# A change to a kernel

A Trainium2 kernel in Tile. Each change is traced through the code before it is run; then its result is given, and at the end why.

## The inputs

From the reference program:

~~~python
kernel_name = 'mk_decoder_postln_d2_seqx_r4_9e67c5'
~~~

The reference program's inputs, by name, type and shape:

~~~text
x: float32 [16, 128, 256]
ctx_1024: float32 [16, 128, 256]
fside_BxSxS2_0: float32 [16, 128, 128]
mask_SxS2_ik0: int32 [128, 128]
L0_attn_gate_norm_w: float32 [256]
L0_attn_gate_w: float32 [8, 256]
L0_attn_shared_gate_w: float32 [1024, 256]
L0_attn_shared_down_w: float32 [256, 512]
L0_attn_expert_gate_w: float32 [8, 1024, 256]
L0_attn_expert_down_w: float32 [8, 256, 512]
L0_xattn_Wq: float32 [256, 256]
L0_xattn_bq: float32 [256]
L0_xattn_Wk: float32 [256, 256]
L0_xattn_bk: float32 [256]
L0_xattn_Wv: float32 [256, 256]
L0_xattn_bv: float32 [256]
L0_xattn_Wo: float32 [256, 256]
L0_xattn_bo: float32 [256]
L0_xattn_distance_scaling: float32 []
L0_ffn_kernel: float32 [256, 256]
L0_ffn_bias: float32 [256]
L0_ffn_a: float32 [256, 16]
L0_ffn_b: float32 [16, 256]
L1_attn_norm_w: float32 [256]
L1_attn_in_proj_w: float32 [256, 1288]
L1_attn_conv_w: float32 [768, 4]
L1_attn_conv_b: float32 [768]
L1_attn_dt_bias: float32 [8]
L1_attn_A_log: float32 [8]
L1_attn_D: float32 [8]
L1_attn_ssm_norm_w: float32 [512]
L1_attn_out_proj_w: float32 [512, 256]
L1_attn_scorer_w1: float32 [256, 64]
L1_attn_scorer_w2: float32 [64, 1]
L1_attn_summ_w: float32 [256, 64]
L1_attn_q_w: float32 [256, 64]
L1_attn_k_w: float32 [64, 64]
L1_attn_v_w: float32 [64, 256]
L1_attn_gate_w: float32 [512, 256]
L1_xattn_W_q: float32 [256, 1024]
L1_xattn_W_k: float32 [256, 1024]
L1_xattn_W_v: float32 [256, 1024]
L1_xattn_W_o: float32 [1024, 256]
L1_ffn_gate_w: float32 [8, 256]
L1_ffn_w_gate: float32 [8, 1024, 256]
L1_ffn_w_up: float32 [8, 1024, 256]
L1_ffn_w_down: float32 [8, 256, 1024]
~~~

## The kernel

This version passes the check below. Parts that the changes do not touch are left out, as marked.

~~~python
from contextlib import ExitStack
from types import SimpleNamespace
import concourse.bass as bass
import concourse.tile as tile
from concourse import mybir
from concourse.masks import make_identity
F32 = mybir.dt.float32
F16 = mybir.dt.float16
BF16 = mybir.dt.bfloat16
I32 = mybir.dt.int32
U32 = mybir.dt.uint32
AF = mybir.ActivationFunctionType
ALU = mybir.AluOpType
AX = mybir.AxisListType
PSUM = bass.MemoryType.PSUM
DRAM = bass.MemoryType.DRAM
P = 128
NB = 16
D = 256
KD = D // P
MAGIC = 12582912.0
class Kernel:
    def __init__(self, tc, ins, ctx):
        self.tc, self.nc, self.ins = tc, tc.nc, ins
        nc = self.nc
        self.const = ctx.enter_context(tc.tile_pool(name="const", bufs=1))
        self.x = [self.new(self.const, [P, D], F32, f"x{b}") for b in range(NB)]
        self.ident = self.new(self.const, [P, P], F32, "ident")
        make_identity(nc, self.ident)
        self.identb = self.new(self.const, [P, P], BF16, "identb")
        nc.vector.tensor_copy(self.identb, self.ident)
        self.ones = self.new(self.const, [P, P], F32, "ones")
        nc.vector.memset(self.ones, 1.0)
        self.upper = self.new(self.const, [P, P], F32, "upper")
        nc.gpsimd.affine_select(
            out=self.upper, in_=self.ones, compare_op=ALU.is_ge, fill=0.0, base=0,
            pattern=[[1, P]], channel_multiplier=-1,
        )
        self.lower = self.new(self.const, [P, P], F32, "lower")
        nc.gpsimd.affine_select(
            out=self.lower, in_=self.ones, compare_op=ALU.is_gt, fill=0.0, base=0,
            pattern=[[-1, P]], channel_multiplier=1,
        )
        self.mhalf = self.new(self.const, [P, 16], F32, "mhalf")
        nc.gpsimd.memset(self.mhalf, -0.5)
        self.iota = self.new(self.const, [P, 64], F32, "iota")
        nc.gpsimd.iota(
            self.iota, pattern=[[1, 64]], base=0, channel_multiplier=0,
            allow_small_or_imprecise_dtypes=True,
        )
    def new(self, pool, shape, dtype, tag, bufs=None):
        return pool.tile(shape, dtype, name=tag, tag=tag, bufs=bufs)
    def load(self, pool, name, shape, src=None, rearr=None, **kw):
        t = self.new(pool, shape, F32, name)
        src = self.ins[name] if src is None else src
        self.nc.sync.dma_start(t, src.rearrange(rearr, **kw) if rearr else src)
        return t
    def rows(self, pool, name, n):
        t = self.new(pool, [P, n], F32, name)
        self.nc.sync.dma_start(t, self.ins[name].partition_broadcast(P))
        return t
    def rsqrt(self, pool, out, sums, scale, eps, tag):
        n = out.shape[-1]
        t = self.new(pool, [P, n], F32, tag)[: out.shape[0]]
        self.nc.gpsimd.tensor_scalar(t, sums, scale, eps, ALU.mult, ALU.add)
        self.nc.gpsimd.tensor_tensor(out, t, self.mhalf[: out.shape[0], :n], ALU.pow)
    def layernorm(self, pool, out, r):
        nc = self.nc
        st = self.new(pool, [P, 6], F32, "ln_st")
        nc.vector.bn_stats(st, r)
        mv = self.new(pool, [P, 2], F32, "ln_mv")
        nc.vector.bn_aggr(mv, st)
        rs = self.new(pool, [P, 1], F32, "ln_rs")
        self.rsqrt(pool, rs, mv[:, 1:2], 1.0, 1e-5, "ln_t")
        nc.vector.tensor_scalar(out, r, mv[:, 0:1], rs, ALU.subtract, ALU.mult)
    def transposed(self, ps, dst, tiles, tag, scale=None):
        nc = self.nc
        for k in range(dst.shape[1]):
            pt = self.new(ps, [P, 512], F32, tag)
            for i, t in enumerate(tiles):
                nc.tensor.transpose(pt[:, i * P:(i + 1) * P], t[:, k * P:(k + 1) * P], self.ident)
            n = len(tiles) * P
            if scale is not None:
                nc.vector.tensor_scalar(dst[:, k, :], pt[:, :n], scale[:, k:k + 1], None, ALU.mult)
            else:
                nc.scalar.copy(dst[:, k, :], pt[:, :n])
NE = 8
CAP = 320
FF = 512
CHUNKS = [(0, 128), (128, 128), (256, 64)]
def stage0(K, ahead):
    tc, nc = K.tc, K.nc
    x = K.x
    with ExitStack() as ctx:
        wp = ctx.enter_context(tc.tile_pool(name="s0_w", bufs=2))
        keep = ctx.enter_context(tc.tile_pool(name="s0_keep", bufs=1))
        work = ctx.enter_context(tc.tile_pool(name="s0_work", bufs=2))
        small = ctx.enter_context(tc.tile_pool(name="s0_small", bufs=4))
        dram = ctx.enter_context(tc.tile_pool(name="s0_dram", bufs=1, space=DRAM))
        ps = ctx.enter_context(tc.tile_pool(name="s0_ps", bufs=2, space=PSUM))
        for b in range(NB):
            nc.sync.dma_start(x[b], K.ins["x"][b])
        y_dram = K.new(dram, [NE * CAP, D], F32, "y_dram")
        def weights(e):
            out = []
            for name, nk, n in (("gate", 2, 2 * FF), ("down", 4, D)):
                w = K.new(wp, [P, nk, n], F32, f"w_{name}")
                nc.sync.dma_start(w, K.ins[f"w_{name}"][e].rearrange("(k p) n -> p k n", p=P))
                wf = w.rearrange("p k n -> p (k n)")
                t = K.new(wp, [P, nk * n], F32, "w_t")
                acc = K.new(small, [P, 1], F32, f"w_acc_{name}")
                nc.scalar.activation(t, wf, AF.Abs, accum_out=acc)
                tot = K.new(ps, [P, 1], F32, "ps_s")
                nc.tensor.matmul(tot, K.ones, acc, start=True, stop=True)
                mean = K.new(small, [P, 1], F32, f"w_mean_{name}")
                nc.vector.tensor_scalar(mean, tot, 1.0 / (P * nk * n), 1e-5, ALU.mult, ALU.max)
                s = K.new(small, [P, 1], F32, f"w_s_{name}")
                nc.vector.reciprocal(s, mean)
                back = K.new(small, [P, 1], F32, f"w_back_{name}")
                nc.vector.tensor_scalar(back, mean, 1.0 / 127.0, None, ALU.mult)
                q = K.new(wp, [P, nk, n], BF16, f"q_{name}")
                qf = q.rearrange("p k n -> p (k n)")
                t = K.new(wp, [P, nk * n], F32, "w_t")
                nc.vector.tensor_scalar(t, wf, s, 1.0, ALU.mult, ALU.min)
                nc.gpsimd.tensor_scalar(t, t, -1.0, MAGIC, ALU.max, ALU.add)
                nc.vector.tensor_scalar(qf, t, MAGIC, None, ALU.subtract)
                out += [q, back]
            return out
        ss = K.new(keep, [P, NB], F32, "ss")
        am = K.new(keep, [P, NB], F32, "am")
        for b in range(NB):
            junk = K.new(work, [P, D], F32, "junk")
            nc.scalar.activation(junk, x[b], AF.Square, accum_out=ss[:, b:b + 1])
            nc.vector.tensor_reduce(am[:, b:b + 1], x[b], AX.X, ALU.max, apply_absolute_value=True)
        rs_bit = K.new(keep, [P, NB], F32, "rs_bit")
        K.rsqrt(small, rs_bit, ss, 1.0 / D, 1e-8, "rs_t")
        rs_gate = K.new(keep, [P, NB], F32, "rs_gate")
        K.rsqrt(small, rs_gate, ss, 1.0 / D, 1e-6, "rs_t")
        a = K.new(keep, [P, NB], F32, "a")
        nc.vector.tensor_tensor(a, am, rs_bit, ALU.mult)
        nc.vector.tensor_scalar(a, a, 1e-5, None, ALU.max)
        sc = K.new(keep, [P, NB], F32, "sc")
        nc.vector.reciprocal(sc, a)
        nc.vector.tensor_scalar(sc, sc, 127.0, None, ALU.mult)
        xq = K.new(keep, [P, NB, D], BF16, "xq")
        for b in range(NB):
            t = K.new(work, [P, D], F32, "xq_t")
            nc.vector.tensor_scalar(t, x[b], rs_bit[:, b:b + 1], sc[:, b:b + 1], ALU.mult, ALU.mult)
            nc.vector.tensor_scalar(xq[:, b, :], t, MAGIC, MAGIC, ALU.add, ALU.subtract)
        a3 = K.new(keep, [P, NB, 3], BF16, "a3")
        rest = a
        for i in range(3):
            nc.vector.tensor_copy(a3[:, :, i], rest)
            if i < 2:
                r = K.new(small, [P, NB], F32, "a_rest")
                nc.vector.tensor_tensor(r, rest, a3[:, :, i], ALU.subtract)
                rest = r
        xT = K.new(work, [P, KD, NB * P], F32, "xT", bufs=1)
        nc.scalar.dma_start(xT, K.ins["xT"].rearrange("(k p) n -> p k n", p=P))
        gw = K.load(keep, "gate_wT", [P, KD, NE], rearr="(k p) e -> p k e", p=P)
        gn = K.load(keep, "gate_norm_w", [P, KD], rearr="(k p) -> p k", p=P)
        for k in range(KD):
            nc.vector.tensor_scalar(gw[:, k, :], gw[:, k, :], gn[:, k:k + 1], None, ALU.mult)
        lg_ps = K.new(ps, [P, NB, NE], F32, "ps_s")
        for b in range(NB):
            for k in range(KD):
                nc.tensor.matmul(
                    lg_ps[:, b, :], xT[:, k, b * P:(b + 1) * P], gw[:, k, :],
                    start=(k == 0), stop=(k == KD - 1),
                )
        W3 = [P, NB, NE]
        def over(v):
            return v.unsqueeze(2).to_broadcast(W3)
        pr = K.new(keep, W3, F32, "pr")
        nc.vector.tensor_tensor(pr, lg_ps, over(rs_gate), ALU.mult)
        softmax8(K, small, pr)
        W4 = [P, NB, NE, NE]
        before = K.new(keep, [P, NE, NE], F32, "before")
        nc.gpsimd.affine_select(
            out=before, in_=K.ones[:, :NE * NE].rearrange("p (e j) -> p e j", j=NE),
            compare_op=ALU.is_gt, fill=0.0, base=0, pattern=[[1, NE], [-1, NE]], channel_multiplier=0,
        )
        me, other = pr.unsqueeze(3).to_broadcast(W4), pr.unsqueeze(2).to_broadcast(W4)
        gt = K.new(work, W4, F32, "rank_gt", bufs=1)
        nc.vector.tensor_tensor(gt, other, me, ALU.is_gt)
        eq = K.new(work, W4, F32, "rank_eq", bufs=1)
        nc.vector.tensor_tensor(eq, other, me, ALU.is_equal)
        nc.vector.tensor_tensor(eq, eq, before.unsqueeze(1).to_broadcast(W4), ALU.mult)
        nc.vector.tensor_tensor(gt, gt, eq, ALU.add)
        rank = K.new(keep, W3, F32, "rank")
        nc.vector.tensor_reduce(rank, gt, AX.X, ALU.add)
        sel = K.new(keep, W3, F32, "sel")
        nc.vector.tensor_scalar(sel, pr, 0.0, None, ALU.is_gt)
        top = K.new(keep, W3, F32, "top")
        nc.vector.tensor_scalar(top, rank, 2.0, None, ALU.is_lt)
        nc.vector.tensor_tensor(sel, sel, top, ALU.mult)
        cum = K.new(ps, W3, F32, "ps_s")
        nc.tensor.matmul(cum, K.upper, sel, start=True, stop=False)
        for b in range(NB - 1):
            n = NB - 1 - b
            nc.tensor.matmul(
                cum[:, b + 1:, :], K.ones, sel[:, b, :].unsqueeze(1).to_broadcast([P, n, NE]),
                start=False, stop=(b == NB - 2),
            )
        pos = K.new(keep, W3, F32, "pos")
        nc.vector.tensor_copy(pos, cum)
        kept = K.new(keep, W3, F32, "kept")
        nc.vector.tensor_scalar(kept, pos, float(CAP), None, ALU.is_le)
        nc.vector.tensor_tensor(kept, kept, sel, ALU.mult)
        nc.vector.tensor_tensor(pos, pos, kept, ALU.mult)
        nc.vector.tensor_scalar(pos, pos, 1.0, None, ALU.subtract)
        wk = K.new(keep, W3, F32, "wk")
        nc.vector.tensor_tensor(wk, pr, kept, ALU.mult)
        eoff = K.new(keep, [P, NE], F32, "eoff")
        nc.gpsimd.iota(
            eoff, pattern=[[CAP, NE]], base=0, channel_multiplier=0,
            allow_small_or_imprecise_dtypes=True,
        )
        row = K.new(keep, W3, F32, "row")
        nc.vector.tensor_tensor(row, pos, eoff.unsqueeze(1).to_broadcast(W3), ALU.add)
        nc.vector.tensor_tensor(row, row, kept, ALU.mult)
        idx, wt = [], []
        for k in range(2):
            is_k = K.new(small, W3, F32, "is_k")
            nc.vector.tensor_scalar(is_k, rank, float(k), None, ALU.is_equal)
            t = K.new(small, W3, F32, "pick")
            nc.vector.tensor_tensor(t, is_k, row, ALU.mult)
            f = K.new(small, [P, NB], F32, "idx_f")
            nc.vector.tensor_reduce(f, t, AX.X, ALU.add)
            i = K.new(keep, [P, NB], U32, f"idx{k}")
            nc.vector.tensor_copy(i, f)
            t = K.new(small, W3, F32, "pick")
            nc.vector.tensor_tensor(t, is_k, wk, ALU.mult)
            w = K.new(keep, [P, NB], F32, f"wt{k}")
            nc.vector.tensor_reduce(w, t, AX.X, ALU.add)
            idx.append(i)
            wt.append(w)
        slots = K.new(keep, [P, CAP], F16, "slots")
        nc.gpsimd.iota(
            slots, pattern=[[1, CAP]], base=0, channel_multiplier=0,
            allow_small_or_imprecise_dtypes=True,
        )
        def mlp(xqT, a_col, n, w):
            qg, bg, qd, bd = w
            s1 = K.new(small, [P, 1], F32, "m_s1")[:n]
            nc.vector.tensor_scalar(s1, a_col, bg[:n], None, ALU.mult)
            pg = K.new(ps, [P, FF], F32, "ps_g")[:n]
            py = K.new(ps, [P, FF], F32, "ps_y")[:n]
            for k in range(KD):
                nc.tensor.matmul(pg, xqT[:, k, :], qg[:, k, :FF], start=(k == 0), stop=(k == KD - 1))
            for k in range(KD):
                nc.tensor.matmul(py, xqT[:, k, :], qg[:, k, FF:], start=(k == 0), stop=(k == KD - 1))
            sg = K.new(work, [P, FF], F32, "m_sg")[:n]
            nc.scalar.activation(sg, pg, AF.Silu, scale=s1)
            h = K.new(work, [P, FF], F32, "m_h")[:n]
            nc.vector.scalar_tensor_tensor(h, py, s1, sg, ALU.mult, ALU.mult)
            ss = K.new(small, [P, 1], F32, "m_ss")[:n]
            nc.scalar.activation(sg, h, AF.Square, accum_out=ss)
            am = K.new(small, [P, 1], F32, "m_am")[:n]
            nc.vector.tensor_reduce(am, h, AX.X, ALU.max, apply_absolute_value=True)
            rs = K.new(small, [P, 1], F32, "m_rs")[:n]
            K.rsqrt(small, rs, ss, 1.0 / FF, 1e-8, "m_rt")
            a2 = K.new(small, [P, 1], F32, "m_a2")[:n]
            nc.vector.tensor_scalar(a2, am, rs, 1e-5, ALU.mult, ALU.max)
            s2 = K.new(small, [P, 1], F32, "m_s2")[:n]
            nc.vector.reciprocal(s2, a2)
            nc.vector.tensor_scalar(s2, s2, 127.0, None, ALU.mult)
            s3 = K.new(small, [P, 1], F32, "m_s3")[:n]
            nc.vector.tensor_scalar(s3, a2, bd[:n], None, ALU.mult)
            nc.vector.tensor_scalar(h, h, rs, s2, ALU.mult, ALU.mult)
            hq = K.new(work, [P, FF], BF16, "m_hq")[:n]
            nc.vector.tensor_scalar(hq, h, MAGIC, MAGIC, ALU.add, ALU.subtract)
            pt = K.new(ps, [P, 4, P], BF16, "ps_t")
            for k in range(4):
                nc.tensor.transpose(pt[:, k, :n], hq[:, k * P:(k + 1) * P], K.identb[:n, :n])
            hT = K.new(work, [P, 4, P], BF16, "m_hT")
            nc.scalar.copy(hT[:, :, :n], pt[:, :, :n])
            po = K.new(ps, [P, D], F32, "ps_s")[:n]
            for k in range(4):
                nc.tensor.matmul(po, hT[:, k, :n], qd[:, k, :], start=(k == 0), stop=(k == 3))
            return po, s3
        w = weights(NE)
        ahead()
        for b in range(NB):
            pt = K.new(ps, [P, 4, P], BF16, "ps_t")
            for k in range(KD):
                nc.tensor.transpose(pt[:, k, :], xq[:, b, k * P:(k + 1) * P], K.identb)
            xqT = K.new(work, [P, KD, P], BF16, "xqT")
            nc.scalar.copy(xqT, pt[:, :KD, :])
            po, s = mlp(xqT, a[:, b:b + 1], P, w)
            nc.vector.scalar_tensor_tensor(x[b], po, s, x[b], ALU.mult, ALU.add)
        for e in range(NE):
            w = weights(e)
            hot = K.new(work, [P, NB, CAP], BF16, "hot")
            for b in range(NB):
                nc.vector.tensor_scalar(hot[:, b, :], slots, pos[:, b, e:e + 1], None, ALU.is_equal)
            xeT = K.new(work, [P, KD, CAP], BF16, "xeT")
            for k in range(KD):
                pg = K.new(ps, [P, FF], F32, "ps_g" if k else "ps_y")
                for b in range(NB):
                    nc.tensor.matmul(
                        pg[:, :CAP], xq[:, b, k * P:(k + 1) * P], hot[:, b, :],
                        start=(b == 0), stop=(b == NB - 1),
                    )
                nc.scalar.copy(xeT[:, k, :], pg[:, :CAP])
            for c0, n in CHUNKS:
                pa = K.new(ps, [P, 3], F32, "ps_s")[:n]
                for b in range(NB):
                    nc.tensor.matmul(
                        pa, hot[:, b, c0:c0 + n], a3[:, b, :], start=(b == 0), stop=(b == NB - 1),
                    )
                ae = K.new(small, [P, 1], F32, "ae")[:n]
                nc.vector.tensor_reduce(ae, pa, AX.X, ALU.add)
                po, s = mlp(xeT[:, :, c0:c0 + n], ae, n, w)
                y = K.new(work, [P, D], F32, "y")[:n]
                nc.scalar.mul(y, po, s)
                nc.sync.dma_start(y_dram[e * CAP + c0:e * CAP + c0 + n, :], y)
        for b in range(NB):
            for k in range(2):
                g = K.new(work, [P, D], F32, f"g{k}")
                nc.gpsimd.indirect_dma_start(
                    out=g[:], out_offset=None, in_=y_dram[:],
                    in_offset=bass.IndirectOffsetOnAxis(ap=idx[k][:, b:b + 1], axis=0),
                )
                nc.vector.scalar_tensor_tensor(x[b], g, wt[k][:, b:b + 1], x[b], ALU.mult, ALU.add)
            K.layernorm(small, x[b], x[b])
def softmax8(K, small, pr):
    nc = K.nc
    m = K.new(small, [P, NB], F32, "sm_m")
    nc.vector.tensor_reduce(m, pr, AX.X, ALU.max)
    nc.vector.tensor_tensor(pr, pr, m.unsqueeze(2).to_broadcast([P, NB, NE]), ALU.subtract)
    nc.scalar.activation(pr, pr, AF.Exp)
    s = K.new(small, [P, NB], F32, "sm_s")
    nc.vector.tensor_reduce(s, pr, AX.X, ALU.add)
    nc.vector.reciprocal(s, s)
    nc.vector.tensor_tensor(pr, pr, s.unsqueeze(2).to_broadcast([P, NB, NE]), ALU.mult)
NH = 16
HD = 16
def load1(K, pool):
    w = SimpleNamespace()
    w.q, w.k, w.v, w.o = (
        K.load(pool, n, [P, KD, D], rearr="(k p) n -> p k n", p=P)
        for n in ("l0x_WqT", "l0x_WkT", "l0x_WvT", "l0x_WoT")
    )
    w.bq, w.bk = (K.load(pool, n, [P, KD], rearr="(k p) -> p k", p=P) for n in ("l0x_bq", "l0x_bk"))
    w.bv, w.bo = (K.rows(pool, n, D) for n in ("l0x_bv", "l0x_bo"))
    w.dist = K.load(pool, "dist", [P, NB, P], rearr="b q k -> q b k")
    w.scale = K.rows(pool, "dist_scale", 1)
    return w
def stage1(K, w, ctxT):
    tc, nc = K.tc, K.nc
    x = K.x
    with ExitStack() as ctx:
        keep = ctx.enter_context(tc.tile_pool(name="s1_keep", bufs=1))
        grp = ctx.enter_context(tc.tile_pool(name="s1_grp", bufs=2))
        work = ctx.enter_context(tc.tile_pool(name="s1_work", bufs=2))
        small = ctx.enter_context(tc.tile_pool(name="s1_small", bufs=4))
        ps = ctx.enter_context(tc.tile_pool(name="s1_ps", bufs=2, space=PSUM))
        bias = w.dist
        tiny = K.new(keep, [P, 1], F32, "tiny")
        nc.vector.memset(tiny, 1e-9)
        nds = K.new(keep, [P, 1], F32, "nds")
        nc.vector.tensor_scalar(nds, w.scale, -1.0, None, ALU.mult)
        nc.vector.tensor_tensor(nds, nds, w.scale, ALU.min)
        for g in range(4):
            bg = bias[:, 4 * g:4 * g + 4, :]
            nc.scalar.activation(bg, bg, AF.Ln, bias=tiny)
            nc.gpsimd.tensor_scalar(bg, bg, nds, 1.0, ALU.mult, ALU.mult)
        pi = K.new(keep, [P, 1], I32, "pi")
        nc.gpsimd.iota(pi, pattern=[[0, 1]], base=0, channel_multiplier=1)
        nc.vector.tensor_scalar(pi, pi, 4, 1, ALU.logical_shift_right, ALU.bitwise_and)
        odd = K.new(keep, [P, 1], F32, "odd")
# ... lines 373 to 375 left out
        for g in range(4):
            cols = slice(g * 512, g * 512 + 512)
            xT = K.new(grp, [P, KD, 512], F32, "xT")
            K.transposed(ps, xT, x[4 * g:4 * g + 4], "ps_m")
            qT = K.new(grp, [P, KD, 512], F32, "qT")
            kT = [K.new(grp, [P, KD, 512], F32, f"kT{j}") for j in range(2)]
# ... lines 382 to 391 left out
            for b in range(4 * g, 4 * g + 4):
# ... lines 393 to 433 left out
                K.layernorm(small, x[b], r)
def attend(K, small, ps, s, scale):
    nc = K.nc
    m = K.new(small, [P, NH], F32, "at_m")
    for i in range(2):
        mine = slice(8 * i, 8 * i + 8)
# ... lines 440 to 445 left out
        pt = K.new(ps, [P, 4, P], F32, "ps_t")
# ... lines 447 to 452 left out
def load2(K, pool):
    w = SimpleNamespace()
    w.kernel = K.load(pool, "l0f_kernel", [P, KD, D], rearr="(k p) n -> p k n", p=P)
    w.aT = K.load(pool, "l0f_aT", [16, D])
    w.b = K.load(pool, "l0f_b", [16, D])
    w.bias = K.rows(pool, "l0f_bias", D)
    return w
def stage2(K, wts):
    tc, nc = K.tc, K.nc
    x = K.x
    with ExitStack() as ctx:
        work = ctx.enter_context(tc.tile_pool(name="s2_work", bufs=3))
        small = ctx.enter_context(tc.tile_pool(name="s2_small", bufs=4))
        ps = ctx.enter_context(tc.tile_pool(name="s2_ps", bufs=2, space=PSUM))
        w = wts.kernel
        am = K.new(small, [P, 1], F32, "am")
        nc.vector.tensor_reduce(am, w, AX.XY, ALU.max, apply_absolute_value=True)
# ... lines 470 to 475 left out
        scale = K.new(small, [P, 1], F32, "scale")
# ... lines 477 to 479 left out
        wf = w.rearrange("p k n -> p (k n)")
# ... lines 481 to 497 left out
SH = 8
SP = 64
DI = SH * SP
NST = 128
CONV = DI + 2 * NST
CG = CONV // P
TAPS = 4
SLOTS = 50
SUM = 64
# ... lines 507 to 521 left out
    w.gate = K.load(pool, "l1a_gate_w", [P, 2 * KD, D], rearr="(k p) n -> p k n", p=P)
    return w
def stage3(K, w):
    tc, nc = K.tc, K.nc
    with ExitStack() as ctx:
        keep = ctx.enter_context(tc.tile_pool(name="s3_keep", bufs=1))
# ... lines 528 to 539 left out
def ssm(K, w, m):
    tc, nc = K.tc, K.nc
    x = K.x
    with ExitStack() as ctx:
        grp = ctx.enter_context(tc.tile_pool(name="s3_grp", bufs=2))
        work = ctx.enter_context(tc.tile_pool(name="s3_work", bufs=2))
        small = ctx.enter_context(tc.tile_pool(name="s3_small", bufs=2))
        ps = ctx.enter_context(tc.tile_pool(name="s3_ps", bufs=2, space=PSUM))
        ss = K.new(grp, [P, NB], F32, "ss", bufs=1)
# ... lines 549 to 551 left out
        rs = K.new(grp, [P, NB], F32, "rs", bufs=1)
        K.rsqrt(small, rs, ss, 1.0 / D, 1e-5, "rs_t")
        for g in range(4):
# ... lines 555 to 579 left out
            W = [P, 4, SH]
# ... lines 581 to 679 left out
def memory(K, w, m):
    tc, nc = K.tc, K.nc
    x = K.x
    with ExitStack() as ctx:
        one = ctx.enter_context(tc.tile_pool(name="s3m_one", bufs=1))
        work = ctx.enter_context(tc.tile_pool(name="s3m_work", bufs=2))
        small = ctx.enter_context(tc.tile_pool(name="s3m_small", bufs=4))
        dram = ctx.enter_context(tc.tile_pool(name="s3m_dram", bufs=1, space=DRAM))
        ps = ctx.enter_context(tc.tile_pool(name="s3m_ps", bufs=2, space=PSUM))
# ... lines 689 to 694 left out
        row = K.new(one, [P, NB, P], F32, "row")
# ... lines 696 to 722 left out
        nc.tensor.matmul(ptot, K.ones, sums, start=True, stop=True)
# ... lines 724 to 730 left out
        iota = K.iota[:, :SLOTS]
# ... lines 732 to 752 left out
        W = [P, NB, SLOTS]
# ... lines 754 to 801 left out
HK = 64
NC = NH * HK // P
AV = [(0, 6), (6, 5), (11, 5)]
def load4(K, pool):
    w = SimpleNamespace()
    w.q, w.k, w.v = (
        K.load(pool, n, [P, KD, NH * HK], rearr="(k p) n -> p k n", p=P)
        for n in ("l1x_W_q", "l1x_W_k", "l1x_W_v")
    )
    w.o = K.load(pool, "l1x_W_o", [P, NC, D], rearr="(k p) n -> p k n", p=P)
    w.mask = K.new(pool, [P, P], I32, "mask")
    K.nc.sync.dma_start(w.mask, K.ins["mask"])
    return w
def stage4(K, w, ctxT):
    tc, nc = K.tc, K.nc
    x = K.x
    with ExitStack() as ctx:
        keep = ctx.enter_context(tc.tile_pool(name="s4_keep", bufs=1))
        grp = ctx.enter_context(tc.tile_pool(name="s4_grp", bufs=2))
        work = ctx.enter_context(tc.tile_pool(name="s4_work", bufs=2))
        small = ctx.enter_context(tc.tile_pool(name="s4_small", bufs=4))
        ps = ctx.enter_context(tc.tile_pool(name="s4_ps", bufs=2, space=PSUM))
# ... lines 824 to 827 left out
        G = 2
# ... lines 829 to 897 left out
TOK = 32
FI = 1024
def load5(K, pool, e):
    w = SimpleNamespace()
    w.gate, w.up, w.down = (
        K.load(pool, n, [P, nk, m], src=K.ins[n][e], rearr="(k p) n -> p k n", p=P)
        for n, nk, m in (("l1f_gateT", KD, FI), ("l1f_upT", KD, FI), ("l1f_downT", FI // P, D))
    )
    return w
def stage5(K, wp, ready, out):
    tc, nc = K.tc, K.nc
    x = K.x
    with ExitStack() as ctx:
        keep = ctx.enter_context(tc.tile_pool(name="s5_keep", bufs=1))
        work = ctx.enter_context(tc.tile_pool(name="s5_work", bufs=2))
        small = ctx.enter_context(tc.tile_pool(name="s5_small", bufs=4))
        ps = ctx.enter_context(tc.tile_pool(name="s5_ps", bufs=2, space=PSUM))
        gw = K.load(keep, "l1f_gate_wT", [P, KD, NE], rearr="(k p) e -> p k e", p=P)
        pa = K.new(ps, [P, NB, NE], F32, "ps_y")
# ... lines 917 to 924 left out
        pt = K.new(ps, [P, P], F32, "ps_y")
# ... lines 926 to 928 left out
        for _ in range(TOK // 8):
# ... lines 930 to 932 left out
        sel = K.new(keep, [P, P], F32, "sel")
        nc.vector.tensor_scalar(sel, left, 0.0, None, ALU.is_lt)
        cum = K.new(keep, [P, P], F32, "cum")
# ... lines 936 to 938 left out
        pt = K.new(ps, [P, P], F32, "ps_y")
        nc.tensor.transpose(pt, cum, K.ident)
        pos = K.new(keep, [P, NB, NE], F32, "pos")
        nc.vector.tensor_copy(pos.rearrange("p b e -> p (b e)"), pt)
        W = [P, NE, 4, TOK]
        xin = K.new(keep, [P, KD, NE, NB * TOK], F32, "xin")
        back = K.new(keep, [P, 4, NE, P], F32, "back")
# ... lines 946 to 1008 left out
def decoder(tc, ins, out):
    with ExitStack() as ctx:
        K = Kernel(tc, ins, ctx)
        def pool(stack, name, **kw):
            return stack.enter_context(tc.tile_pool(name=name, **{"bufs": 1, **kw}))
# ... lines 1014 to 1018 left out
                def ahead():
                    w.ctxT = K.load(shared, "ctxT", [P, KD, NB * P], rearr="(k p) n -> p k n", p=P)
                    w.one, w.two = load1(K, p12), load2(K, p12)
# ... lines 1022 to 1036 left out
    def T(a):
        return np.ascontiguousarray(np.swapaxes(a, -1, -2))
# ... lines 1039 to 1072 left out
def kernel(**inputs):
# ... lines 1074 to 1077 left out
    ins = {
        n[len("in_"):-len("_dram")]: nc.dram_tensor(n, v.shape, mybir.dt.from_np(v.dtype), kind="ExternalInput").ap()
        for n, v in arrays.items()
    }
    out = nc.dram_tensor("out_0_dram", (NB, P, D), F32, kind="ExternalOutput").ap()
# ... lines 1083 to 1087 left out
~~~

## The check

Each version is built for the chip and then run in the instruction-level simulator with its race detector on. The run must end, and the outputs must be finite and agree with the reference within bounds. A version can fail by a data race, a semaphore race, a deadlock, NaN or inf, wrong values, a read of memory that it has not written, or a refusal by the build. The simulator fills memory that was never written with NaN and refuses most reads of bytes that still belong to an earlier tile. Tile gives a tile its slot at its first write; tiles of one tag take their slots in the order in which the code first writes them, while other ready work may be reordered; a deadlock over slots is found when the kernel is built. The race detector takes semaphore waits and drains, with what follows from them, as order. Queue order serves between TensorE's matmuls and transposes, except in the row-tile case below; on another engine it does not order a compute instruction's write after an earlier compute instruction's read, whatever the distance. It also counts as data races, when nothing orders them, two engines on one PSUM bank and 32-partition quadrant, reads included; two matmuls from different row tiles of one tiling mode into one bank and quadrant; and two Pool instructions in which different Q7 cores both read or both write the same 16 partitions, the cores being counted from each operand's start partition. A wait on an engine's compute instruction covers its earlier compute instructions. Most reads of SBUF or PSUM bytes last written under another tensor's name are refused, padding included.

## Change 1, to the kernel above

~~~diff
--- before.py
+++ after.py
@@ -87,7 +87,8 @@
 NE = 8
 CAP = 320
 FF = 512
-CHUNKS = [(0, 128), (128, 128), (256, 64)]
+PAIR = 2 * CAP
+QW = D // 2 + 4
 def stage0(K, ahead):
     tc, nc = K.tc, K.nc
     x = K.x
@@ -100,38 +101,45 @@
         ps = ctx.enter_context(tc.tile_pool(name="s0_ps", bufs=2, space=PSUM))
         for b in range(NB):
             nc.sync.dma_start(x[b], K.ins["x"][b])
-        y_dram = K.new(dram, [NE * CAP, D], F32, "y_dram")
+        magic = K.new(keep, [P, 1], F32, "magic")
+        nc.vector.memset(magic, MAGIC)
+        parts = K.new(keep, [P, 2], F32, "parts")
+        nc.vector.memset(parts[:, 0:1], 1.0 / (D * 2 * FF))
+        nc.vector.memset(parts[:, 1:2], 1.0 / (D * FF))
         def weights(e):
-            out = []
-            for name, nk, n in (("gate", 2, 2 * FF), ("down", 4, D)):
-                w = K.new(wp, [P, nk, n], F32, f"w_{name}")
-                nc.sync.dma_start(w, K.ins[f"w_{name}"][e].rearrange("(k p) n -> p k n", p=P))
-                wf = w.rearrange("p k n -> p (k n)")
-                t = K.new(wp, [P, nk * n], F32, "w_t")
-                acc = K.new(small, [P, 1], F32, f"w_acc_{name}")
-                nc.scalar.activation(t, wf, AF.Abs, accum_out=acc)
-                tot = K.new(ps, [P, 1], F32, "ps_s")
-                nc.tensor.matmul(tot, K.ones, acc, start=True, stop=True)
-                mean = K.new(small, [P, 1], F32, f"w_mean_{name}")
-                nc.vector.tensor_scalar(mean, tot, 1.0 / (P * nk * n), 1e-5, ALU.mult, ALU.max)
-                s = K.new(small, [P, 1], F32, f"w_s_{name}")
-                nc.vector.reciprocal(s, mean)
-                back = K.new(small, [P, 1], F32, f"w_back_{name}")
-                nc.vector.tensor_scalar(back, mean, 1.0 / 127.0, None, ALU.mult)
-                q = K.new(wp, [P, nk, n], BF16, f"q_{name}")
-                qf = q.rearrange("p k n -> p (k n)")
-                t = K.new(wp, [P, nk * n], F32, "w_t")
-                nc.vector.tensor_scalar(t, wf, s, 1.0, ALU.mult, ALU.min)
-                nc.gpsimd.tensor_scalar(t, t, -1.0, MAGIC, ALU.max, ALU.add)
-                nc.vector.tensor_scalar(qf, t, MAGIC, None, ALU.subtract)
-                out += [q, back]
-            return out
+            w = K.new(wp, [P, 3, 4 * D], F32, "w")
+            nc.sync.dma_start(w[:, :2, :], K.ins["w_gate"][e].rearrange("(k p) n -> p k n", p=P))
+            nc.sync.dma_start(
+                w[:, 2, :].rearrange("p (k n) -> p k n", n=D), K.ins["w_down"][e].rearrange("(k p) n -> p k n", p=P),
+            )
+            wf = w.rearrange("p k n -> p (k n)")
+            gate, down = slice(0, 2 * 4 * D), slice(2 * 4 * D, 3 * 4 * D)
+            acc = K.new(small, [P, 2], F32, "w_acc")
+            q = K.new(wp, [P, 3, 4 * D], BF16, "q", bufs=5)
+            qf = q.rearrange("p k n -> p (k n)")
+            nc.scalar.activation(qf[:, gate], wf[:, gate], AF.Abs, accum_out=acc[:, 0:1])
+            nc.vector.tensor_reduce(acc[:, 1:2], wf[:, down], AX.X, ALU.add, apply_absolute_value=True)
+            tot = K.new(ps, [P, 2], F32, "ps_o")
+            nc.tensor.matmul(tot, K.ones, acc, start=True, stop=True)
+            mean = K.new(small, [P, 2], F32, "w_mean")
+            nc.vector.tensor_tensor(mean, tot, parts, ALU.mult)
+            nc.vector.tensor_scalar(mean, mean, 1e-5, None, ALU.max)
+            s = K.new(small, [P, 2], F32, "w_s")
+            nc.vector.reciprocal(s, mean)
+            back = K.new(small, [P, 2], F32, "w_back", bufs=10)
+            nc.vector.tensor_scalar(back, mean, 1.0 / 127.0, None, ALU.mult)
+            nc.scalar.activation(wf[:, gate], wf[:, gate], AF.Identity, scale=s[:, 0:1], bias=magic)
+            nc.scalar.activation(wf[:, down], wf[:, down], AF.Identity, scale=s[:, 1:2], bias=magic)
+            nc.vector.tensor_scalar(qf, wf, MAGIC, 1.0, ALU.subtract, ALU.min)
+            nc.vector.tensor_scalar(qf, qf, -1.0, None, ALU.max)
+            return q, q[:, 2, :].rearrange("p (k n) -> p k n", n=D), back
         ss = K.new(keep, [P, NB], F32, "ss")
         am = K.new(keep, [P, NB], F32, "am")
         for b in range(NB):
             junk = K.new(work, [P, D], F32, "junk")
             nc.scalar.activation(junk, x[b], AF.Square, accum_out=ss[:, b:b + 1])
             nc.vector.tensor_reduce(am[:, b:b + 1], x[b], AX.X, ALU.max, apply_absolute_value=True)
+        shared = weights(NE)
         rs_bit = K.new(keep, [P, NB], F32, "rs_bit")
         K.rsqrt(small, rs_bit, ss, 1.0 / D, 1e-8, "rs_t")
         rs_gate = K.new(keep, [P, NB], F32, "rs_gate")
@@ -142,30 +150,25 @@
         sc = K.new(keep, [P, NB], F32, "sc")
         nc.vector.reciprocal(sc, a)
         nc.vector.tensor_scalar(sc, sc, 127.0, None, ALU.mult)
-        xq = K.new(keep, [P, NB, D], BF16, "xq")
+        xq = K.new(keep, [P, NB, QW], I32, "xq")
+        nc.vector.memset(xq[:, :, D // 2:], 0)
         for b in range(NB):
             t = K.new(work, [P, D], F32, "xq_t")
             nc.vector.tensor_scalar(t, x[b], rs_bit[:, b:b + 1], sc[:, b:b + 1], ALU.mult, ALU.mult)
-            nc.vector.tensor_scalar(xq[:, b, :], t, MAGIC, MAGIC, ALU.add, ALU.subtract)
-        a3 = K.new(keep, [P, NB, 3], BF16, "a3")
-        rest = a
-        for i in range(3):
-            nc.vector.tensor_copy(a3[:, :, i], rest)
-            if i < 2:
-                r = K.new(small, [P, NB], F32, "a_rest")
-                nc.vector.tensor_tensor(r, rest, a3[:, :, i], ALU.subtract)
-                rest = r
-        xT = K.new(work, [P, KD, NB * P], F32, "xT", bufs=1)
-        nc.scalar.dma_start(xT, K.ins["xT"].rearrange("(k p) n -> p k n", p=P))
+            nc.vector.tensor_scalar(xq[:, b, :D // 2].bitcast(BF16), t, MAGIC, MAGIC, ALU.add, ALU.subtract)
+        nc.vector.tensor_copy(xq[:, :, D // 2:D // 2 + 1].bitcast(F32), a.unsqueeze(2))
         gw = K.load(keep, "gate_wT", [P, KD, NE], rearr="(k p) e -> p k e", p=P)
         gn = K.load(keep, "gate_norm_w", [P, KD], rearr="(k p) -> p k", p=P)
         for k in range(KD):
             nc.vector.tensor_scalar(gw[:, k, :], gw[:, k, :], gn[:, k:k + 1], None, ALU.mult)
-        lg_ps = K.new(ps, [P, NB, NE], F32, "ps_s")
+        lg_ps = K.new(ps, [P, NB, NE], F32, "ps_o")
         for b in range(NB):
+            if b % 4 == 0:
+                xT = K.new(work, [P, KD, 4 * P], F32, "xT")
+                nc.scalar.dma_start(xT, K.ins["xT"].rearrange("(k p) n -> p k n", p=P)[:, :, b * P:(b + 4) * P])
             for k in range(KD):
                 nc.tensor.matmul(
-                    lg_ps[:, b, :], xT[:, k, b * P:(b + 1) * P], gw[:, k, :],
+                    lg_ps[:, b, :], xT[:, k, b % 4 * P:(b % 4 + 1) * P], gw[:, k, :],
                     start=(k == 0), stop=(k == KD - 1),
                 )
         W3 = [P, NB, NE]
@@ -181,9 +184,11 @@
             compare_op=ALU.is_gt, fill=0.0, base=0, pattern=[[1, NE], [-1, NE]], channel_multiplier=0,
         )
         me, other = pr.unsqueeze(3).to_broadcast(W4), pr.unsqueeze(2).to_broadcast(W4)
-        gt = K.new(work, W4, F32, "rank_gt", bufs=1)
+        gt, eq = (
+            K.new(work, [P, 5, FF], F32, "m_h")[:, :2, :].rearrange("p a (b e j) -> p (a b) e j", e=NE, j=NE)
+            for _ in range(2)
+        )
         nc.vector.tensor_tensor(gt, other, me, ALU.is_gt)
-        eq = K.new(work, W4, F32, "rank_eq", bufs=1)
         nc.vector.tensor_tensor(eq, other, me, ALU.is_equal)
         nc.vector.tensor_tensor(eq, eq, before.unsqueeze(1).to_broadcast(W4), ALU.mult)
         nc.vector.tensor_tensor(gt, gt, eq, ALU.add)
@@ -194,31 +199,51 @@
         top = K.new(keep, W3, F32, "top")
         nc.vector.tensor_scalar(top, rank, 2.0, None, ALU.is_lt)
         nc.vector.tensor_tensor(sel, sel, top, ALU.mult)
-        cum = K.new(ps, W3, F32, "ps_s")
-        nc.tensor.matmul(cum, K.upper, sel, start=True, stop=False)
-        for b in range(NB - 1):
-            n = NB - 1 - b
-            nc.tensor.matmul(
-                cum[:, b + 1:, :], K.ones, sel[:, b, :].unsqueeze(1).to_broadcast([P, n, NE]),
-                start=False, stop=(b == NB - 2),
-            )
+        first = K.new(keep, [P, NE, NB], F32, "first")
+        nc.vector.memset(first, 1.0)
+        nc.vector.memset(first[:, :, 0:1], 0.0)
+        sel_e = sel.rearrange("p b e -> p e b")
+        sofar = K.new(keep, [P, NE, NB], F32, "sofar")
+        nc.vector.tensor_copy(sofar, sel_e)
+        run = K.new(keep, [P, NE, NB], F32, "run")
+        nc.vector.tensor_tensor_scan(
+            run.rearrange("p e b -> p (e b)"), first.rearrange("p e b -> p (e b)"),
+            sofar.rearrange("p e b -> p (e b)"), 0.0, ALU.mult, ALU.add,
+        )
+        nc.vector.tensor_tensor(run, run, sofar, ALU.subtract)
+        cum = K.new(ps, [P, NE, NB], F32, "ps_o")
+        nc.tensor.matmul(cum, K.upper, sofar, start=True, stop=False)
+        nc.tensor.matmul(cum, K.ones, run, start=False, stop=True)
         pos = K.new(keep, W3, F32, "pos")
-        nc.vector.tensor_copy(pos, cum)
+        nc.vector.tensor_copy(pos, cum.rearrange("p e b -> p b e"))
         kept = K.new(keep, W3, F32, "kept")
         nc.vector.tensor_scalar(kept, pos, float(CAP), None, ALU.is_le)
         nc.vector.tensor_tensor(kept, kept, sel, ALU.mult)
-        nc.vector.tensor_tensor(pos, pos, kept, ALU.mult)
-        nc.vector.tensor_scalar(pos, pos, 1.0, None, ALU.subtract)
         wk = K.new(keep, W3, F32, "wk")
         nc.vector.tensor_tensor(wk, pr, kept, ALU.mult)
-        eoff = K.new(keep, [P, NE], F32, "eoff")
+        at = K.new(keep, [P, NE], F32, "at")
+        jump = K.new(keep, [P, NE], F32, "jump")
+        for e in range(NE):
+            nc.vector.memset(at[:, e:e + 1], float(PAIR * (e // 2) + 2 * P * (e % 2) - 1))
+            nc.vector.memset(jump[:, e:e + 1], float(64 if e % 2 else 2 * P))
+        row = K.new(keep, W3, F32, "row")
+        nc.vector.tensor_scalar(row, pos, 2.0 * P, None, ALU.is_gt)
+        nc.vector.tensor_tensor(row, row, jump.unsqueeze(1).to_broadcast(W3), ALU.mult)
+        nc.vector.tensor_tensor(row, row, pos, ALU.add)
+        nc.vector.tensor_tensor(row, row, at.unsqueeze(1).to_broadcast(W3), ALU.add)
+        nc.vector.tensor_tensor(row, row, kept, ALU.mult)
+        away = K.new(keep, [P, NB], F32, "away")
         nc.gpsimd.iota(
-            eoff, pattern=[[CAP, NE]], base=0, channel_multiplier=0,
-            allow_small_or_imprecise_dtypes=True,
+            away, pattern=[[P, NB]], base=NE * CAP, channel_multiplier=1, allow_small_or_imprecise_dtypes=True,
         )
-        row = K.new(keep, W3, F32, "row")
-        nc.vector.tensor_tensor(row, pos, eoff.unsqueeze(1).to_broadcast(W3), ALU.add)
-        nc.vector.tensor_tensor(row, row, kept, ALU.mult)
+        xs = K.new(dram, [NE * CAP + NB * P, QW], I32, "xs_dram")
+        y_dram = K.new(dram, [NE * CAP, D], F32, "y_dram")
+        zero = K.new(keep, [P, QW], I32, "zero")
+        nc.vector.memset(zero, 0)
+        n = NE * CAP // P
+        nc.sync.dma_start(
+            xs[:NE * CAP, :].rearrange("(t p) c -> p t c", p=P), zero.unsqueeze(1).to_broadcast([P, n, QW]),
+        )
         idx, wt = [], []
         for k in range(2):
             is_k = K.new(small, W3, F32, "is_k")
@@ -235,89 +260,125 @@
             nc.vector.tensor_reduce(w, t, AX.X, ALU.add)
             idx.append(i)
             wt.append(w)
-        slots = K.new(keep, [P, CAP], F16, "slots")
-        nc.gpsimd.iota(
-            slots, pattern=[[1, CAP]], base=0, channel_multiplier=0,
-            allow_small_or_imprecise_dtypes=True,
-        )
-        def mlp(xqT, a_col, n, w):
-            qg, bg, qd, bd = w
-            s1 = K.new(small, [P, 1], F32, "m_s1")[:n]
-            nc.vector.tensor_scalar(s1, a_col, bg[:n], None, ALU.mult)
-            pg = K.new(ps, [P, FF], F32, "ps_g")[:n]
-            py = K.new(ps, [P, FF], F32, "ps_y")[:n]
-            for k in range(KD):
-                nc.tensor.matmul(pg, xqT[:, k, :], qg[:, k, :FF], start=(k == 0), stop=(k == KD - 1))
-            for k in range(KD):
-                nc.tensor.matmul(py, xqT[:, k, :], qg[:, k, FF:], start=(k == 0), stop=(k == KD - 1))
-            sg = K.new(work, [P, FF], F32, "m_sg")[:n]
-            nc.scalar.activation(sg, pg, AF.Silu, scale=s1)
-            h = K.new(work, [P, FF], F32, "m_h")[:n]
-            nc.vector.scalar_tensor_tensor(h, py, s1, sg, ALU.mult, ALU.mult)
-            ss = K.new(small, [P, 1], F32, "m_ss")[:n]
-            nc.scalar.activation(sg, h, AF.Square, accum_out=ss)
-            am = K.new(small, [P, 1], F32, "m_am")[:n]
-            nc.vector.tensor_reduce(am, h, AX.X, ALU.max, apply_absolute_value=True)
-            rs = K.new(small, [P, 1], F32, "m_rs")[:n]
-            K.rsqrt(small, rs, ss, 1.0 / FF, 1e-8, "m_rt")
-            a2 = K.new(small, [P, 1], F32, "m_a2")[:n]
-            nc.vector.tensor_scalar(a2, am, rs, 1e-5, ALU.mult, ALU.max)
-            s2 = K.new(small, [P, 1], F32, "m_s2")[:n]
-            nc.vector.reciprocal(s2, a2)
-            nc.vector.tensor_scalar(s2, s2, 127.0, None, ALU.mult)
-            s3 = K.new(small, [P, 1], F32, "m_s3")[:n]
-            nc.vector.tensor_scalar(s3, a2, bd[:n], None, ALU.mult)
-            nc.vector.tensor_scalar(h, h, rs, s2, ALU.mult, ALU.mult)
-            hq = K.new(work, [P, FF], BF16, "m_hq")[:n]
-            nc.vector.tensor_scalar(hq, h, MAGIC, MAGIC, ALU.add, ALU.subtract)
-            pt = K.new(ps, [P, 4, P], BF16, "ps_t")
-            for k in range(4):
-                nc.tensor.transpose(pt[:, k, :n], hq[:, k * P:(k + 1) * P], K.identb[:n, :n])
-            hT = K.new(work, [P, 4, P], BF16, "m_hT")
-            nc.scalar.copy(hT[:, :, :n], pt[:, :, :n])
-            po = K.new(ps, [P, D], F32, "ps_s")[:n]
-            for k in range(4):
-                nc.tensor.matmul(po, hT[:, k, :n], qd[:, k, :], start=(k == 0), stop=(k == 3))
-            return po, s3
-        w = weights(NE)
+            g = K.new(small, [P, NB], F32, "to_f")
+            nc.vector.scalar_tensor_tensor(g, w, 0.0, away, ALU.is_equal, ALU.mult)
+            nc.vector.tensor_tensor(g, g, f, ALU.add)
+            to = K.new(keep, [P, NB], U32, f"to{k}")
+            nc.vector.tensor_copy(to, g)
+            for b in range(NB):
+                nc.gpsimd.indirect_dma_start(
+                    out=xs[:], out_offset=bass.IndirectOffsetOnAxis(ap=to[:, b:b + 1], axis=0),
+                    in_=xq[:, b, :], in_offset=None,
+                )
+        def mlp(tiles, rows, factor, bg, bd, done):
+            T = len(tiles)
+            xqT = K.new(work, [P, 10, P], BF16, "xqT")
+            for t0 in range(0, T, 4):
+                n = min(4, T - t0)
+                pt = K.new(ps, [P, 8, P], BF16, "ps_t")
+                for t in range(n):
+                    for k in range(KD):
+                        nc.tensor.transpose(pt[:, 2 * t + k, :], rows(t0 + t)[:, k * P:(k + 1) * P], K.identb)
+                nc.scalar.copy(xqT[:, 2 * t0:2 * (t0 + n), :], pt[:, :2 * n, :])
+            s1 = K.new(small, [P, T], F32, "m_s1")
+            nc.vector.tensor_tensor(s1, factor, bg, ALU.mult)
+            h = K.new(work, [P, 5, FF], F32, "m_h")
+            ss = K.new(small, [P, 5], F32, "m_ss")
+            am = K.new(small, [P, 5], F32, "m_am")
+            for t in range(T):
+                pg = K.new(ps, [P, FF], F32, "ps_g")
+                py = K.new(ps, [P, FF], F32, "ps_y")
+                for j, dst in enumerate((pg, py)):
+                    for part, w in tiles[t]:
+                        for k in range(KD):
+                            nc.tensor.matmul(
+                                dst[part, :], xqT[:, 2 * t + k, part], w[0][:, k, FF * j:FF * j + FF],
+                                start=(k == 0), stop=(k == KD - 1),
+                            )
+                sg = K.new(work, [P, FF], F32, "m_sg", bufs=3)
+                nc.scalar.activation(sg, pg, AF.Silu, scale=s1[:, t:t + 1])
+                nc.vector.scalar_tensor_tensor(h[:, t, :], py, s1[:, t:t + 1], sg, ALU.mult, ALU.mult)
+                nc.scalar.activation(sg, h[:, t, :], AF.Square, accum_out=ss[:, t:t + 1])
+                nc.vector.tensor_reduce(am[:, t:t + 1], h[:, t, :], AX.X, ALU.max, apply_absolute_value=True)
+            rs = K.new(small, [P, 5], F32, "m_rs")
+            K.rsqrt(small, rs[:, :T], ss[:, :T], 1.0 / FF, 1e-8, "m_rt")
+            a2 = K.new(small, [P, 5], F32, "m_a2")
+            nc.vector.tensor_tensor(a2[:, :T], am[:, :T], rs[:, :T], ALU.mult)
+            nc.vector.tensor_scalar(a2[:, :T], a2[:, :T], 1e-5, None, ALU.max)
+            s2 = K.new(small, [P, 5], F32, "m_s2")
+            nc.vector.reciprocal(s2[:, :T], a2[:, :T])
+            nc.vector.scalar_tensor_tensor(s2[:, :T], rs[:, :T], 127.0, s2[:, :T], ALU.mult, ALU.mult)
+            s3 = K.new(small, [P, 5], F32, "m_s3")
+            nc.vector.tensor_tensor(s3[:, :T], a2[:, :T], bd, ALU.mult)
+            for t in range(T):
+                if t % 2:
+                    nc.scalar.activation(h[:, t, :], h[:, t, :], AF.Identity, scale=s2[:, t:t + 1], bias=magic)
+                else:
+                    nc.vector.tensor_scalar(h[:, t, :], h[:, t, :], s2[:, t:t + 1], MAGIC, ALU.mult, ALU.add)
+                pt = K.new(ps, [P, 4, P], F32, "ps_t")
+                for k in range(4):
+                    nc.tensor.transpose(pt[:, k, :], h[:, t, k * P:(k + 1) * P], K.ident)
+                hT = K.new(work, [P, 4, P], BF16, "m_hT", bufs=3)
+                if t % 2:
+                    nc.vector.tensor_scalar(hT, pt, MAGIC, None, ALU.subtract)
+                else:
+                    nc.scalar.activation(hT, pt, AF.Identity, bias=unmagic)
+                po = K.new(ps, [P, D], F32, "ps_o")
+                for part, w in tiles[t]:
+                    for k in range(4):
+                        nc.tensor.matmul(po[part, :], hT[:, k, part], w[1][:, k, :], start=(k == 0), stop=(k == 3))
+                done(t, po, s3[:, t:t + 1])
+        unmagic = K.new(keep, [P, 1], F32, "unmagic")
+        nc.vector.memset(unmagic, -MAGIC)
+        every = slice(0, P)
         ahead()
-        for b in range(NB):
-            pt = K.new(ps, [P, 4, P], BF16, "ps_t")
-            for k in range(KD):
-                nc.tensor.transpose(pt[:, k, :], xq[:, b, k * P:(k + 1) * P], K.identb)
-            xqT = K.new(work, [P, KD, P], BF16, "xqT")
-            nc.scalar.copy(xqT, pt[:, :KD, :])
-            po, s = mlp(xqT, a[:, b:b + 1], P, w)
-            nc.vector.scalar_tensor_tensor(x[b], po, s, x[b], ALU.mult, ALU.add)
-        for e in range(NE):
-            w = weights(e)
-            hot = K.new(work, [P, NB, CAP], BF16, "hot")
-            for b in range(NB):
-                nc.vector.tensor_scalar(hot[:, b, :], slots, pos[:, b, e:e + 1], None, ALU.is_equal)
-            xeT = K.new(work, [P, KD, CAP], BF16, "xeT")
-            for k in range(KD):
-                pg = K.new(ps, [P, FF], F32, "ps_g" if k else "ps_y")
-                for b in range(NB):
-                    nc.tensor.matmul(
-                        pg[:, :CAP], xq[:, b, k * P:(k + 1) * P], hot[:, b, :],
-                        start=(b == 0), stop=(b == NB - 1),
-                    )
-                nc.scalar.copy(xeT[:, k, :], pg[:, :CAP])
-            for c0, n in CHUNKS:
-                pa = K.new(ps, [P, 3], F32, "ps_s")[:n]
-                for b in range(NB):
-                    nc.tensor.matmul(
-                        pa, hot[:, b, c0:c0 + n], a3[:, b, :], start=(b == 0), stop=(b == NB - 1),
-                    )
-                ae = K.new(small, [P, 1], F32, "ae")[:n]
-                nc.vector.tensor_reduce(ae, pa, AX.X, ALU.add)
-                po, s = mlp(xeT[:, :, c0:c0 + n], ae, n, w)
-                y = K.new(work, [P, D], F32, "y")[:n]
-                nc.scalar.mul(y, po, s)
-                nc.sync.dma_start(y_dram[e * CAP + c0:e * CAP + c0 + n, :], y)
+        ready = {}
+        def shared4(g):
+            def add(t, po, s):
+                b = 4 * g + t
+                nc.vector.scalar_tensor_tensor(x[b], po, s, x[b], ALU.mult, ALU.add)
+            ab = a[:, 4 * g:4 * g + 4]
+            mlp(
+                [[(every, shared)]] * 4, lambda t: xq[:, 4 * g + t, :D // 2].bitcast(BF16), ab,
+                shared[2][:, 0:1].to_broadcast([P, 4]), shared[2][:, 1:2].to_broadcast([P, 4]), add,
+            )
+        def routed2(j):
+            mine = slice(PAIR * j, PAIR * j + PAIR)
+            xe = K.new(work, [P, 5, QW], I32, "xe")
+            nc.sync.dma_start(xe, xs[mine, :].rearrange("(t p) c -> p t c", p=P))
+            w0, w1 = ready.pop(2 * j), ready.pop(2 * j + 1)
+            backs = []
+            for i in range(2):
+                t = K.new(small, [P, 5], F32, f"m_b{i}")
+                nc.vector.tensor_copy(t[:, 0:2], w0[2][:, i:i + 1].to_broadcast([P, 2]))
+                nc.vector.tensor_copy(t[:, 2:4], w1[2][:, i:i + 1].to_broadcast([P, 2]))
+                nc.vector.tensor_copy(t[:64, 4:5], w0[2][:64, i:i + 1])
+                nc.vector.tensor_copy(t[64:, 4:5], w1[2][64:, i:i + 1])
+                backs.append(t)
+            y = K.new(work, [P, 5, D], F32, "y")
+            def put(t, po, s):
+                if t % 2:
+                    nc.vector.tensor_scalar(y[:, t, :], po, s, None, ALU.mult)
+                else:
+                    nc.scalar.mul(y[:, t, :], po, s)
+            mlp(
+                [[(every, w0)]] * 2 + [[(every, w1)]] * 2 + [[(slice(0, 64), w0), (slice(64, P), w1)]],
+                lambda t: xe[:, t, :D // 2].bitcast(BF16),
+                xe[:, :, D // 2:D // 2 + 1].bitcast(F32).rearrange("p t c -> p (t c)"), *backs, put,
+            )
+            nc.sync.dma_start(y_dram[mine, :].rearrange("(t p) c -> p t c", p=P), y)
+        for g in range(4):
+            shared4(g)
+            if g % 2:
+                ready[g // 2] = weights(g // 2)
+        for j in range(NE // 2):
+            for e in (2 * j + 2, 2 * j + 3):
+                if e < NE:
+                    ready[e] = weights(e)
+            routed2(j)
         for b in range(NB):
             for k in range(2):
-                g = K.new(work, [P, D], F32, f"g{k}")
+                g = K.new(work, [P, D], F32, f"g{k}", bufs=4)
                 nc.gpsimd.indirect_dma_start(
                     out=g[:], out_offset=None, in_=y_dram[:],
                     in_offset=bass.IndirectOffsetOnAxis(ap=idx[k][:, b:b + 1], axis=0),
~~~

### Trace

1. Hunks in order.
- `CHUNKS` becomes `PAIR = 640` and `QW = 132`.
- `weights` now uses one `w` tile, `q` (bufs=5), `w_back` (bufs=10), and `tot` in tag `ps_o`. New constants are `magic` and `parts`.
- `xq` becomes I32 [P,16,132] with BF16 views and the scale `a` in column 128. `a3` goes. `xT` loads in four pieces.
- The rank scratch moves into tag `m_h`. `cum` is made by a scan and two matmuls.
- New row layout through `at`/`jump`. New DRAM tile `xs` is zeroed, then filled by 32 indirect scatters.
- `mlp` handles 4 or 5 tiles. `shared4`/`routed2` replace the one-hot gather. `g0`/`g1` get bufs=4.

2. PSUM. Tags in the pool are `ps_o`, `ps_t`, `ps_g`, `ps_y`, with bufs=2. `pt` is [8,128] BF16 = 2048 bytes or [4,128] F32 = 2048 bytes, `pg`/`py` 2048, `po` 1024. That makes 8 banks exactly, the same count as before with `ps_s`. It fits.

3. `weights`. Does the Abs pass writing `qf[:, gate]` in BF16 spoil the mean? The accumulator adds the fp32 results, as the Trainium skill's activation-table page says, and `acc` is F32. Column 1 comes from `tensor_reduce(acc[:, 1:2], ...)`, so the matmul reads two written columns. `parts` is 1/262144 for gate (256x1024) and 1/131072 for down (512x256), the same divisors as P*nk*n. The scale step gives w*s+MAGIC, the subtract gives the rounded integer, and min 1 / max -1 clip it. Clipping after rounding equals clipping before, since the bounds are integers. The value kept in BF16 between the two passes is at most 1; a very negative one stays negative and is clipped to -1. `q[:, 2, :]` viewed as [4,256] matches the DMA into `w[:, 2, :]`.

4. Slots of `q`. Write order is shared, 0, 1, 2, 3, 4, 5, 6, 7. Weights 0 and 1 are made after `shared4(1)` and `shared4(3)`; 2 and 3 come before `routed2(0)`. These are five live tiles. At j=1, weights 4 takes a slot freed by shared (last read in `shared4(3)`) and 5 takes one freed by 0 (last read in `routed2(0)`), both earlier in the code. At j=2, 6 and 7 need 1 and 2, whose readers are `routed2(0)` and `routed2(1)`. `w_back` has nine tiles in ten slots. No cycle.

5. `xq` and router. `nc.vector.memset(xq[:, :, D // 2:], 0)` covers columns 128..131, the BF16 view fills 0..127, and the copy puts `a` in 128. All 132 words are written under `xq` before the scatter. `xT` pieces: b=0 loads columns 0..511, b=4 512..1023, b=12 1536..2047, and the matmul indexes b%4. Two slots rotate behind matmuls written earlier. `gt, eq` each take one of the two `m_h` slots; [P,2,512] viewed as [16,8,8] is contiguous. Their last reader is the rank reduction, before any `h`.

6. Does the new `cum` still give the same position? `first` is 0 at b=0 and 1 otherwise, so the scan restarts at each expert. `run - sofar` is the exclusive sum over earlier blocks per partition. `upper` adds the inclusive sum inside the block, and `ones` adds all partitions of earlier blocks. The two matmuls share one group with start then no start over 128 columns. Each DVE instruction here has at most one PSUM input. Positions agree.

7. Rows. For e even, pos 1 gives 640j+0, pos 256 gives 255, pos 257 gives 257-1+256=512, pos 320 gives 575. For e odd, pos 1 gives 256, 256 gives 511, 257 gives 256+256+64=576, 320 gives 639. So tiles 0-1 are e0, 2-3 e1, tile 4 lower half e0 and upper half e1. This matches the `tiles` list and the halves of `m_b0`/`m_b1`. The `memset(at...)` values fit.

8. Scatter targets. A token not kept has f=0 and w=0, so `to` is 2560+128b+p, at most 4607 of 4608 rows. Within one DMA, kept rows are unique per expert and the away rows unique per token, so no index repeats. Could a kept token have w equal 0? `sel` demands pr>0, so no. Between DMAs, a token dropped for both k writes the same away row twice. All name `out=xs[:]`, so the dependency tracking sees write after write and waits; the zero fill is likewise a predecessor. The fill is 20 blocks x 128 = 2560 rows, so every row that `routed2` reads is written. Away rows are never read.

9. Empty rows. Zero data and factor 0 give h=0, ss=0, rs=1e4, a2=1e-5, s2 about 1.27e11, product 0. Nothing becomes NaN. A dropped token's `idx` is 0, reading row 0 of `y_dram`, which is finite, times weight 0. All four `mine` ranges of `y_dram` are stored before the gathers.

10. `mlp`. T=5: transposes in chunks of 4 and 1, and the copy reads `pt[:, :2 * n, :]`, all written (8 then 2 blocks). T=4: one chunk. `ss[:, :T]`, `am`, `rs`, `a2`, `s2` are read only over written columns; `mhalf` has 16 columns. `h` holds MAGIC + integer in F32; PE transposes write the input dtype uncast, so 24-bit values survive. Subtraction then gives integers within 127, exact in BF16. Odd and even tiles swap engines; each is legal on its memory. `unmagic` is set before the first call.

11. Split tile t=4. `dst[0:64]` and `dst[64:128]` take K=128 rows, 64 columns, output start partitions 0 and 64. Do the groups clear each other's bits? The zero region is the bank x the quadrants written, as the Trainium skill's PSUM page has it: quadrants 0-1 against 2-3. They use the same row tile, so the row-tile collision does not arise; start 64 is a legal column position.

12. Views. `xe[:, :, 128:129].bitcast(F32)` then "p t c -> p (t c)" merges step 132 count 5 with a dim of size 1; it is expressible as one dim of step 132. Whether the builder's rearrange accepts a size-one inner dim cannot be read from the code; this stays a small build risk. Broadcast factors [P,4] are ordinary step-0 operands.

13. Space. s0_w goes from 52 KiB to 54 KiB. In work, `hot` (20), the old `xT` (16) and rank tiles (8) go; `m_h` 20, `xT` 8, `y` 10, `xe` 5.2, `xqT` 5, `g` 8, `m_sg` 6, `m_hT` 3 come, about level at 69 KiB. Keep gains roughly 2 KiB. The total with other pools cannot be formed, since parts of decoder are left out.

14. Weighing. No traced line breaks. The riskiest new access is the read of `xs` after 32 scatters and a zero fill; it is closed by all of them naming the tile `xs`, with the fill covering all 2560 rows. Remaining doubts are the size-one merge, the few KiB of growth, and rounding from fused multiply-adds. The forecast is that it passes.

Verdict before the run: it passes the check (chance of passing: 77 in 100).

### Result

The version passed the check.

## Why change 1 passed

A near version produced NaN or inf:

~~~text
NonfiniteError: xq_219 has 1 nan elements, 0.002959280303030303%
~~~

From that version to this one (the hunks that bear on the fault; one other is left out):

~~~diff
--- before.py
+++ after.py
@@ -89,5 +89,5 @@
 FF = 512
 PAIR = 2 * CAP
-QW = D + 8
+QW = D // 2 + 4
 def stage0(K, ahead):
     tc, nc = K.tc, K.nc
@@ -151,11 +151,11 @@
         nc.vector.reciprocal(sc, a)
         nc.vector.tensor_scalar(sc, sc, 127.0, None, ALU.mult)
-        xq = K.new(keep, [P, NB, QW], BF16, "xq")
-        nc.vector.memset(xq[:, :, D:], 0.0)
+        xq = K.new(keep, [P, NB, QW], I32, "xq")
+        nc.vector.memset(xq[:, :, D // 2:], 0)
         for b in range(NB):
             t = K.new(work, [P, D], F32, "xq_t")
             nc.vector.tensor_scalar(t, x[b], rs_bit[:, b:b + 1], sc[:, b:b + 1], ALU.mult, ALU.mult)
-            nc.vector.tensor_scalar(xq[:, b, :D], t, MAGIC, MAGIC, ALU.add, ALU.subtract)
-        nc.vector.tensor_copy(xq[:, :, D:D + 2].bitcast(F32), a.unsqueeze(2))
+            nc.vector.tensor_scalar(xq[:, b, :D // 2].bitcast(BF16), t, MAGIC, MAGIC, ALU.add, ALU.subtract)
+        nc.vector.tensor_copy(xq[:, :, D // 2:D // 2 + 1].bitcast(F32), a.unsqueeze(2))
         gw = K.load(keep, "gate_wT", [P, KD, NE], rearr="(k p) e -> p k e", p=P)
         gn = K.load(keep, "gate_norm_w", [P, KD], rearr="(k p) -> p k", p=P)
@@ -237,11 +237,11 @@
             away, pattern=[[P, NB]], base=NE * CAP, channel_multiplier=1, allow_small_or_imprecise_dtypes=True,
         )
-        xs = [K.new(dram, [NE * CAP + NB * P, QW], BF16, "xs_dram")]
+        xs = K.new(dram, [NE * CAP + NB * P, QW], I32, "xs_dram")
         y_dram = K.new(dram, [NE * CAP, D], F32, "y_dram")
-        zero = K.new(keep, [P, QW], BF16, "zero")
-        nc.vector.memset(zero, 0.0)
+        zero = K.new(keep, [P, QW], I32, "zero")
+        nc.vector.memset(zero, 0)
         n = NE * CAP // P
         nc.sync.dma_start(
-            xs[0][:NE * CAP, :].rearrange("(t p) c -> p t c", p=P), zero.unsqueeze(1).to_broadcast([P, n, QW]),
+            xs[:NE * CAP, :].rearrange("(t p) c -> p t c", p=P), zero.unsqueeze(1).to_broadcast([P, n, QW]),
         )
         idx, wt = [], []
@@ -268,5 +268,5 @@
             for b in range(NB):
                 nc.gpsimd.indirect_dma_start(
-                    out=xs[0][:], out_offset=bass.IndirectOffsetOnAxis(ap=to[:, b:b + 1], axis=0),
+                    out=xs[:], out_offset=bass.IndirectOffsetOnAxis(ap=to[:, b:b + 1], axis=0),
                     in_=xq[:, b, :], in_offset=None,
                 )
@@ -340,11 +340,11 @@
             ab = a[:, 4 * g:4 * g + 4]
             mlp(
-                [[(every, shared)]] * 4, lambda t: xq[:, 4 * g + t, :], ab,
+                [[(every, shared)]] * 4, lambda t: xq[:, 4 * g + t, :D // 2].bitcast(BF16), ab,
                 shared[2][:, 0:1].to_broadcast([P, 4]), shared[2][:, 1:2].to_broadcast([P, 4]), add,
             )
         def routed2(j):
             mine = slice(PAIR * j, PAIR * j + PAIR)
-            xe = K.new(work, [P, 5, QW], BF16, "xe")
-            nc.sync.dma_start(xe, xs[0][mine, :].rearrange("(t p) c -> p t c", p=P))
+            xe = K.new(work, [P, 5, QW], I32, "xe")
+            nc.sync.dma_start(xe, xs[mine, :].rearrange("(t p) c -> p t c", p=P))
             w0, w1 = ready.pop(2 * j), ready.pop(2 * j + 1)
             backs = []
~~~

The weak spot is the packed row. A float32 scale `a` travels behind BF16 quantised values and is scattered by `in_=xq[:, b, :]`. Here `xq`, `zero`, `xs` and `xe` are I32, so the scatter and reload read integers. Floats appear only through views of the right type: `.bitcast(BF16)` on `:D // 2` and `.bitcast(F32)` on column `D // 2`.

The near version declared `xq` as BF16 with `QW = D + 8` and wrote `a` through `xq[:, :, D:D + 2].bitcast(F32)`. Read as BF16, the low half of a finite float32 is an arbitrary 16-bit pattern and can be a NaN.

The message fits: 1 of 128 x 264 = 33792 elements is 0.0029592803%, exactly one `xq[:, b, :]`, so the read is likely a scatter source. The transposes take only 128-column slices below `D`.

The deciding rule comes from the message: the simulator tests an operand's elements under the dtype of the view through which it is read, which for `xq[:, b, :]`, read with no bitcast, is the tile's declared dtype. With source and destination of one dtype no cast is asked for, so on a chip the copy should only move bytes; not run.

The trace in hindsight. The forecast was right, but the trace did not reach the risk that the near version exposes. Step 5 came nearest: "the copy puts `a` in 128" and all 132 words written. It settles coverage, not why the row is read as I32 when it is copied. Step 14 named the `xs` read after the scatters as the riskiest access; its fill and shared name do hold, as step 8 counted (2560 rows filled, last target 4607 of 4608).

Step 12 left the size-one merge to the builder's behaviour, and step 13 rested on left-out lines of `decoder`; the pass settles both, together with step 14's rounding doubt.

To carry over. When a change packs float32 bits into a tile that is copied whole, check the dtype under which each copy reads it: as BF16, half of a finite float32 can be a NaN and stop the simulator, while an integer container with typed views avoids that.
